# A change to a kernel

A Trainium2 kernel in raw Bass. Each change is traced through the code before it is run; then its result is given, and at the end why.

## The inputs

From the reference program:

~~~python
kernel_name = 'mk_flamingo_gated_d1_seqx_r8_68a506'
~~~

The reference program's inputs, by name, type and shape:

~~~text
x: float32 [8, 128, 256]
ctx_2048: float32 [8, 128, 256]
mask_Bx1x2048_fk1: float32 [8, 1, 256]
g_xattn: float32 [1]
g_ffn: float32 [1]
L0_xattn_Wq: float32 [128, 128]
L0_xattn_bq: float32 [128]
L0_xattn_Wk: float32 [128, 128]
L0_xattn_bk: float32 [128]
L0_xattn_Wv: float32 [128, 128]
L0_xattn_bv: float32 [128]
L0_ffn_W1: float32 [1024, 256]
L0_ffn_W2: float32 [256, 1024]
~~~

## The kernel

This version passes the check below. Parts that the changes do not touch are left out, as marked.

~~~python
from contextlib import ExitStack
import concourse.bass as bass
from concourse import mybir
F32 = mybir.dt.float32
BF16 = mybir.dt.bfloat16
F16 = mybir.dt.float16
ALU = mybir.AluOpType
ACT = mybir.ActivationFunctionType
AX_X = mybir.AxisListType.X
HD = 8
NEG = 1000000.0
EPS = 1e-5
ROUND = 1536.0
def gated_block(nc, x, ctx_in, mask, g_xattn, g_ffn, Wq, bq, Wk, bk, Wv, bv, W1, W2, out):
    B, C, T = x.shape
    H = C // HD
    FF = W1.shape[0]
    PAIRS = B // 2
# ... lines 19 to 25 stand in the diff
    NEG_FIRST = NEG * HD ** 0.5
    FC = FF // 128
    DC = T // 128
    PROBS = 4
    VEC = 3
    WN = FF * T
    VH = 32
    V_LEN = 2 * DC * H * VH
    O_COLS = (HP + 1) * HD
    with ExitStack() as ctx:
        def sb(name, shape, dt):
            return ctx.enter_context(nc.sbuf_tensor(name, shape, dt))
# ... lines 38 to 41 left out
        ps_exp = psum("ps_exp", [128, 2, 1024], F32)
        ps_max = psum("ps_max", [128, VEC, 512], F32)
        ps_pv = psum("ps_pv", [128, 512], F32)
        x_sb = sb("x_sb", [128, B, T], F32)
        c_sb = sb("c_sb", [128, PAIRS, 2 * T], F32)
        xn = sb("xn", [128, 2 * T], F32)
        mask_b = sb("mask_b", [128, B, T], F32)
        mask_t = sb("mask_t", [128, B, DC], F32)
        mask_s = sb("mask_s", [128, B, DC], F32)
# ... lines 51 to 59 stand in the diff
        row_by = sb("row_by", [128, 2], F32)
        k_mask0 = sb("k_mask0", [128, T], F32)
        bv_b = sb("bv_b", [128, 128], F32)
        gates = sb("gates", [128, 2], F32)
        tg = sb("tg", [128, 2], F32)
        ident = sb("ident", [128, 128], F32)
# ... lines 66 to 76 stand in the diff
        pv_sb = sb("pv_sb", [128, 2, T], F32)
        stats = sb("stats", [128, 2, 6], F32)
        mv = sb("mv", [128, 2, 2], F32)
        rstd = sb("rstd", [128, 2], F32)
        minus_half = sb("minus_half", [128, 2], F32)
        minus_one = sb("minus_one", [128, 1], F32)
        nmx = sb("nmx", [128, 4, DC, HP], F32)
        negm = sb("negm", [HP, T], F32)
# ... lines 85 to 93 left out
        w_nat = [sb(f"w{w + 1}_nat", [128, WN // 128], F32) for w in range(2)]
# ... lines 95 to 98 left out
        y = sb("y", [128, T], F32)
        yq = sb("yq", [128, T], F16)
# ... lines 101 to 111 stand in the diff
            ln2_stats y_ready y_max y_scale yq_ready tanh_done up_out h_max h_scale hq_ready stored
            w_sum w_scaled w_rounded w_quant w_copied dve pool""".split()
        S = {n: sem(n) for n in names}
# ... lines 115 to 134 stand in the diff
            return g % 2 == 1 and g < AHEAD
        MIX = ("q", "k", "shift", "y_turn", "h_turn")
# ... lines 137 to 148 left out
        exp_at = {u: n for n, u in enumerate(exp_order)}
        mix_order = [u for u in exp_order if u[0] in MIX]
        mix_at = {u: n for n, u in enumerate(mix_order)}
        FIRST_ORDER = [("k", 0), ("q", 0), ("k", 1), ("q", 1), ("k", 2), ("q", 2), ("k", 3), ("q", 3)]
        def first_bank(what, u):
            if u < 2:
                return {("k", 0): ps_pv[:], ("q", 0): ps_max[:, 2, :], ("k", 1): ps_exp[:, 1, 512:1024],
# ... lines 156 to 216 stand in the diff
            sp.wait_ge(S["stored"], 16 * B)
        @block.gpsimd
        def _(pool):
            n = [0]
            def link(ins):
                n[0] += 1
                ins.then_inc(S["pool"], 1)
                pool.wait_ge(S["pool"], n[0])
            def identity(eye):
# ... lines 226 to 254 stand in the diff
                nc.gpsimd.tensor_tensor(rows[:, 0, u, 0:T], rows[:, 0, u, 0:T], m, ALU.mult).then_inc(S["first_mask"], 1)
# ... lines 256 to 270 stand in the diff
                link(nc.gpsimd.affine_select(out=v, in_=v, compare_op=ALU.not_equal, fill=1.0, base=0,
                                             pattern=[[-16, 2], [-32, 4], [-1, HD]], channel_multiplier=1))
# ... lines 273 to 283 stand in the diff
                v = v_aug[:, p % 2, 16:16 + V_LEN].rearrange("s (i n) -> s i n", i=2 * DC)
                v = v.rearrange("s i (h d) -> s i h d", h=H)
                m = mask_s[:, 2 * p:2 * p + 2, :].rearrange("s b c -> s (b c)").unsqueeze(2).unsqueeze(3)
# ... lines 287 to 293 stand in the diff
                                                  rstd[:, i:i + 1], ALU.subtract, ALU.mult)
# ... lines 295 to 302 stand in the diff
                                        ALU.mult).then_inc(S["qk_ready"], 1)
            def normalise_y(b):
                pool.wait_ge(S["ln2_stats"], b + 1)
                link(inverse_std(mv2[:, 1:2], rstd2[:], minus_half[:, 0:1]))
                nc.gpsimd.tensor_scalar(y[:], x_sb[:, b, :], mv2[:, 0:1], rstd2[:], ALU.subtract, ALU.mult).then_inc(S["y_ready"], 1)
# ... lines 308 to 310 left out
            def quantise_y(b):
                at = [ys[:, b, i:i + 1] for i in range(4)]
                pool.wait_ge(S["y_max"], b + 1)
                quant_scale(at, 1e-5, 1.0 / 127.0)
                if b >= 1:
                    pool.wait_ge(S["exp_full"], exp_at[("y_turn", b - 1)] + 1)
# ... lines 317 to 326 stand in the diff
                    pool.wait_ge(S["exp_full"], exp_at[("h_turn", b - 1)] + 1)
                nc.gpsimd.tensor_scalar(hq[:], hb[:], at[3], ROUND, ALU.mult, ALU.add).then_inc(S["hq_ready"], 1)
# ... lines 329 to 338 stand in the diff
                        pair_normalise(i)
                    if what in ("k", "q"):
# ... lines 341 to 346 left out
                        quantise_y(i)
                    if what == "h_quant":
# ... lines 349 to 383 stand in the diff
                if p:
# ... lines 385 to 391 stand in the diff
                    act.wait_ge(S["w_sum"], i)
                nc.scalar.activation(hb[:], w_nat[i // 2][:, i % 2 * FF:(i % 2 + 1) * FF], ACT.Abs,
# ... lines 394 to 399 left out
            def copy_weights(w):
                n = exp_at[("w_turn", w)]
                act.wait_ge(S["exp_full"], n + 1)
                for half in range(2):
# ... lines 404 to 407 left out
                    else:
                        dst = w2T[:, 4 * half:4 * half + 4, :]
                        src = src.rearrange("f (c d) -> f c d", c=4)
                    nc.scalar.activation(dst, src, ACT.Copy, bias=-ROUND).then_inc(S["w_copied"], 1)
            for s in range(-AHEAD, LAST):
                if 0 <= s < SLOTS:
                    act.wait_ge(S["exp_full"], exp_at[("exp", s)] + 1)
                    if s >= PROBS:
# ... lines 416 to 423 stand in the diff
                    nc.scalar.activation(pv_sb[:, q // 2 % 2, :], ps_pv[:, 0:T], ACT.Copy).then_inc(S["pv_copied"], 1)
                for what, i in events(s):
                    if what in ("first2", "first3"):
                        evac_first("k", int(what[-1]))
# ... lines 428 to 434 stand in the diff
                        round_weights(i)
                    if what == "w_turn":
# ... lines 437 to 439 left out
                    if what in ("shift", "y_turn", "upa", "upb", "h_turn"):
                        n = exp_at[(what, i)]
                        bank = ps_exp[:, n % 2, :]
                        act.wait_ge(S["exp_full"], n + 1)
                    if what == "shift":
# ... lines 445 to 450 stand in the diff
                        nc.scalar.activation(yT[:], bank[:, 0:T // 2].bitcast(F16), ACT.Copy,
                                             bias=-ROUND).then_inc(S["mix_out"], 1)
# ... lines 453 to 458 left out
                    if what == "h_turn":
                        if i >= 1:
                            act.wait_ge(S["vec_full"], vec_at[("down", i - 1)] + 1)
                        nc.scalar.activation(hT[:], bank[:, 0:512].bitcast(F16), ACT.Copy, bias=-ROUND).then_inc(S["mix_out"], 1)
        @block.vector
        def _(dve):
            n = [0]
            def link(ins):
# ... lines 467 to 514 stand in the diff
                    dve.wait_ge(S["ld_bv"], 16)
                if p < 2:
                    dve.wait_ge(S["v_clear"], p + 1)
                else:
                    dve.wait_ge(S["pv_done"], QUADS // PAIRS * (p - 1))
                out_v = v_aug[:, p % 2, 16:16 + V_LEN].rearrange("s (i h d) -> s i h d", i=2 * DC, h=H)[:, :, :, 0:HD]
# ... lines 521 to 544 stand in the diff
                if g % 4 == 0 and n >= 4:
                    dve.wait_ge(S["exp_full"], exp_at[("shift", n - 4)] + 1)
# ... lines 547 to 591 left out
            def y_max(b):
                dve.wait_ge(S["y_ready"], b + 1)
                nc.vector.tensor_reduce(ys[:, b, 0:1], y[:], AX_X, ALU.max, apply_absolute_value=True).then_inc(S["y_max"], 1)
            def silu(b, half):
                at = exp_at[(("upa", "upb")[half], b)]
                here = slice(512 * half, 512 * half + 512)
# ... lines 598 to 606 stand in the diff
                dve.wait_ge(S["vec_full"], at + 1)
                nc.vector.scalar_tensor_tensor(out=x_sb[:, b, :], in0=ps_max[:, at % VEC, 0:T], scalar=hs[:, b, 4:5],
                                               in1=x_sb[:, b, :], op0=ALU.mult, op1=ALU.add).then_inc(S["vec_out"], 1)
            for s in range(-AHEAD, LAST):
# ... lines 611 to 618 left out
                for what, i in events(s):
# ... lines 620 to 635 left out
                    if what == "y_max":
                        y_max(i)
                    if what == "ha":
# ... lines 639 to 645 stand in the diff
        def _(pe):
            def turn_projection(what, loaded):
                pe.wait_ge(S[loaded], 16)
                nc.tensor.transpose(turn_bank[what][:, 0:128], wqkv[:, "qkv".index(what), :], ident[:]).then_inc(S["wT_ready"], 1)
            def project(what, p, bank):
                o = "qkv".index(what)
# ... lines 652 to 659 stand in the diff
                    if p:
                        pe.wait_ge(S["xn_ready"], p)
# ... lines 662 to 664 left out
                for j in range(2 * DC):
                    ins = nc.tensor.matmul(bank[:, j * 128:(j + 1) * 128], c_sb[:, p, j * 128:(j + 1) * 128],
                                           wT[:, 2, :], start=True, stop=True)
                return ins
            def project_first(what, u):
                o = "qk".index(what)
# ... lines 671 to 696 stand in the diff
                pe.wait_ge(S["ld_mflat"], 16)
                nc.tensor.transpose(turn_bank["m"][:, 0:B * DC], mflat[:], ident[0:16, 0:16]).then_inc(S["wT_ready"], 1)
            def take_vec(u):
# ... lines 700 to 705 stand in the diff
            def take_exp(u):
                n = exp_at[u]
                if n == 0:
                    pe.wait_ge(S["weights_T"], 2)
                elif n == 1:
                    pe.wait_ge(S["first_set"], 4)
                else:
                    what, i = exp_order[n - 2]
                    if what == "exp":
# ... lines 715 to 763 left out
            def attend(q, c):
                b, half = q // 4, q % 2
                if c == 0:
                    pe.wait_ge(S["exp_done"], 2 * q + 2)
                    pe.wait_ge(S["v_ready"], b // 2 + 1)
                    if half == 0 and q:
                        pe.wait_ge(S["pv_copied"], q // 2)
                for j in range(4):
                    h = 4 * (q % 4) + j
                    g = 2 * q + j // 2
                    o = (j % 2) * 512 + c * T
                    v0 = 16 + ((b % 2 * DC + c) * H + h) * VH - 16 * half
                    ins = nc.tensor.matmul(ps_pv[32 * j:32 * j + 32, 0:T], v_aug[:, b // 2 % 2, v0:v0 + 32],
                                           probs[:, g % PROBS, o:o + T], start=(half == 0 and c == 0), stop=(half == 1 and c == 1))
                if c == 1:
                    ins.then_inc(S["pv_done"], 1)
# ... lines 780 to 833 left out
            for s in range(-AHEAD, LAST):
# ... lines 835 to 843 left out
                for c in range(DC):
# ... lines 845 to 849 left out
                    if to_max:
                        for hh in range(2):
                            ins = max_scores(to_max[hh], g, hh, c)
                            if c == DC - 1:
                                ins.then_inc(S["vec_full"], 1)
                    if to_beside is not None:
                        for hh in range(2):
# ... lines 857 to 864 stand in the diff
                    if what == "first2":
                        pe.wait_ge(S["first_set"], 2)
                        project_first("k", 2)
                        project_first("q", 2)
                    if what == "first3":
                        pe.wait_ge(S["first_bias"], 2)
# ... lines 871 to 910 left out
~~~

## The check

Each version is built for the chip and then run in the instruction-level simulator with its race detector on. The run must end, and the outputs must be finite and agree with the reference within bounds. A version can fail by a data race, a semaphore race, a deadlock, NaN or inf, wrong values, a read of memory that it has not written, or a refusal by the build. The simulator fills memory that was never written with NaN and refuses most reads of bytes that still belong to an earlier tile.

## Change 1, to the kernel above

~~~diff
--- before.py
+++ after.py
@@ -19,7 +19,7 @@
     HP = H // 2
     SLOTS = B * HP
     QUADS = SLOTS // 2
-    AHEAD = 9
+    AHEAD = 7
     QH = H // 4
     MASK_ROW = HD
     SHIFT_ROW = HD + 1
@@ -51,9 +51,8 @@
         wqkv = sb("wqkv", [128, 3, 128], F32)
         wT = sb("wT", [128, 3, 128], F32)
         wT4 = sb("wT4", [128, 2, QH, 128], F32)
-        brow = sb("brow", [1, 2, QH, 128], F32)
-        brow_std = sb("brow_std", [1, 2, 128], F32)
-        unit = sb("unit", [1, 2], F32)
+        brow = sb("brow", [2 * QH, 128], F32)
+        brow_std = sb("brow_std", [2, 128], F32)
         biases = sb("biases", [128, 2 * QH + 2], F32)
         row_mask = sb("row_mask", [128, 1], F32)
         row_shift = sb("row_shift", [128, 1], F32)
@@ -66,11 +65,12 @@
         ident16 = sb("ident16", [128, 128], F16)
         ones = sb("ones", [128, 128], F32)
         sel = sb("sel", [128, O_COLS], F32)
-        q4 = sb("q4", [128, PAIRS, QH, 2 * T], F32)
-        k4 = sb("k4", [128, PAIRS, QH, 2 * T], F32)
+        q4 = sb("q4", [128, 2, QH, 2 * T], F32)
+        k4 = sb("k4", [128, 2, QH, 2 * T], F32)
         qk = sb("qk", [128, 2, 2 * T], F32)
         mrow = sb("mrow", [4, B * T], F32)
         one_t = sb("one_t", [4, 2 * T], F32)
+        zero_t = sb("zero_t", [4, 2 * T], F32)
         mflat = sb("mflat", [16, 128], F32)
         v_aug = sb("v_aug", [128, 2, V_LEN + VH], F32)
         probs = sb("probs", [128, PROBS, 1024], F32)
@@ -101,11 +101,11 @@
         yT = sb("yT", [128, T], BF16)
         ys = sb("ys", [128, B, 4], F32)
         hb = sb("hb", [128, FF], F32)
-        hs = sb("hs", [128, B, 5], F32)
+        hs = sb("hs", [128, B, 6], F32)
         hq = sb("hq", [128, FF], F16)
         hT = sb("hT", [128, FF], BF16)
-        names = """ld_x0 ld_x1 ld_x_rest ld_mask0 ld_mask_rest ld_mrow ld_mflat ld_wq ld_wk ld_wv ld_bias ld_bv ld_gates ld_w1 ld_w2
-            consts rows_clear rows_set mrow_ready wT_ready weights_T std_T v_T bias_std bias_full bias_ready mask_ready tg_ready
+        names = """ld_x0 ld_xe ld_x1 ld_x_rest ld_mask0 ld_mask1 ld_mask_rest ld_ce ld_mrow ld_mflat ld_wq ld_wk ld_wv ld_bias ld_bias_std ld_bv ld_gates ld_w1 ld_w2
+            consts rows_clear rows_set k_mask mrow_ready wT_ready weights_T std_T v_T bias_full bias_ready bias_std mask_ready tg_ready
             ln_stats rstd_ready xn_first xn_ready first_ready first_set first_bias first_mask qk_ready v_ready v_clear
             vec_full vec_out amax_out mix_out exp_full exp_done
             shift_in pv_done pv_copied
@@ -115,20 +115,21 @@
         ld_c = [sem(f"ctx_in{p}") for p in range(PAIRS)]
         qk_rows = [sem(f"qk_rows_in{p}") for p in range(PAIRS)]
         fixed_rows = [sem(f"fixed_rows_in{p}") for p in range(PAIRS)]
-        PAIR_EVENTS = {"clear": -16, "stats": -14, "xn": -12, "k": -10, "q": -9, "rows": -8}
-        FIRST_EVENTS = {"first2": -9, "k": -8, "first3": -7, "q": -7, "rows": -7, "turn_v": -6, "copy_v": -5, "v": -4}
-        V_AT = 8
-        HALF_EVENTS = {"shift": 5 - AHEAD}
-        ENTRY_EVENTS = {"att": 10, "back": 12, "y_max": 15, "y_quant": 15, "y_turn": 17, "upa": 18, "upb": 19, "ha": 19,
-                        "hb": 20, "h_quant": 20, "h_turn": 23, "down": 24}
-        W_EVENTS = {"w_sum0": 1, "w_sum1": 2, "w_sum2": 3, "w_sum3": 4, "w_total": 5, "w_round0": 6, "w_round1": 7,
-                    "w_clip0": 8, "w_round2": 8, "w_round3": 9, "w_turn0": 9, "w_clip1": 10, "w_turn1": 11}
-        LAST = HP * (B - 1) + 25
+        PAIR_EVENTS = {"fixed": -10, "stats": -10, "xn": -9, "k": -8, "rows_k": -7, "q": -6, "rows_q": -5}
+        FIRST_EVENTS = {"first2": -7, "k": -6, "q": -6, "first3": -5, "rows_k": -5, "rows_q": -5, "turn_v": -4, "copy_v": -4,
+                        "mrow": -4, "load_w": -4, "v": -3, "clear": -2}
+        V_AT = 3
+        HALF_EVENTS = {"shift": 4 - AHEAD}
+        ENTRY_EVENTS = {"att": 9, "back": 11, "y_max": 13, "y_quant": 13, "y_turn": 15, "upa": 16, "ha": 16, "ra": 17,
+                        "upb": 18, "hb": 18, "rb": 19, "h_quant": 19, "h_turn": 21, "down": 23}
+        W_EVENTS = {"w_sum0": 4, "w_sum1": 5, "w_sum2": 6, "w_sum3": 7, "w_total": 8, "w_round0": 9, "w_round1": 10,
+                    "w_clip0": 11, "w_round2": 11, "w_round3": 12, "w_turn0": 13, "w_clip1": 13, "w_turn1": 15}
+        LAST = HP * (B - 1) + 24
         def events(s):
-            use = [(w, 0) for w, at in FIRST_EVENTS.items() if s == at]
+            use = [(w, n) for n in range(2 * B) for w, at in HALF_EVENTS.items() if s == HP // 2 * n + at]
+            use += [(w, 0) for w, at in FIRST_EVENTS.items() if s == at]
             use += [(w, p) for p in range(1, PAIRS) for w, at in PAIR_EVENTS.items() if s == 16 * p - AHEAD + at]
             use += [("v", p) for p in range(1, PAIRS) if s == 16 * p - V_AT]
-            use += [(w, n) for n in range(2 * B) for w, at in HALF_EVENTS.items() if s == HP // 2 * n + at]
             use += [(w[:-1], int(w[-1])) if w[-1] in "0123" else (w, 0) for w, at in W_EVENTS.items() if s == at]
             return use + [(w, b) for b in range(B) for w, at in ENTRY_EVENTS.items() if s == HP * b + at]
         def beside(g):
@@ -156,61 +157,73 @@
                         ("q", 1): ps_exp[:, 1, 0:512]}[what, u][:, 0:T]
             return ps_pv[:, 0:T] if what == "k" else ps_pv[:, T:2 * T]
         turn_bank = {"k": ps_exp[:, 0, 0:512], "q": ps_exp[:, 0, 512:1024], "v": ps_pv[:], "m": ps_pv[:, 128:256]}
-        bias_bank = ps_exp[:, 1, 0:512]
+        bias_bank, std_bank = ps_max[:, 0, 0:2 * QH], ps_max[:, 1, 0:2]
         block = ctx.enter_context(nc.Block())
         def at_rows(rows, b, h):
-            return rows[32 * (h % 4):32 * (h % 4) + 32, b // 2, h // 4, (b % 2) * T:(b % 2 + 1) * T]
+            return rows[32 * (h % 4):32 * (h % 4) + 32, b // 2 % 2, h // 4, (b % 2) * T:(b % 2 + 1) * T]
         def columns(p):
             return slice(0 if p else T, 2 * T)
         @block.sync
         def _(sp):
-            sp.dma_start(mflat[:], mask.rearrange("b o (c s) -> (b o c) s", s=128)).then_inc(S["ld_mflat"], 16)
-            sp.dma_start(x_sb[:, 0:2, :], x[0:2].rearrange("b c t -> c b t")).then_inc(S["ld_x0"], 16)
-            sp.dma_start(wqkv[:, 1, :], Wk).then_inc(S["ld_wk"], 16)
-            sp.dma_start(wqkv[:, 0, :], Wq).then_inc(S["ld_wq"], 16)
+            def load_x(b0, b1, done):
+                sp.dma_start(x_sb[:, b0:b1, :], x[b0:b1].rearrange("b c t -> c b t")).then_inc(done, 16)
             def load_mask(b0, b1, done):
                 sp.dma_start(mask_b[:, b0:b1, :].rearrange("p b t -> p (b t)"),
                              mask[b0:b1].rearrange("b o t -> o (b t)").to_broadcast([128, (b1 - b0) * T])).then_inc(done, 16)
-            load_mask(0, 2, S["ld_mask0"])
-            sp.dma_start(mrow[:], mask.rearrange("b o t -> o (b t)").to_broadcast([4, B * T])).then_inc(S["ld_mrow"], 16)
-            sp.dma_start(wqkv[:, 2, :], Wv).then_inc(S["ld_wv"], 16)
-            sp.dma_start(x_sb[:, 2:4, :], x[2:4].rearrange("b c t -> c b t")).then_inc(S["ld_x1"], 16)
-            load_mask(2, B, S["ld_mask_rest"])
-            sp.dma_start(x_sb[:, 4:B, :], x[4:B].rearrange("b c t -> c b t")).then_inc(S["ld_x_rest"], 16)
-            for p in range(2, PAIRS):
+            def load_ctx(p):
                 sp.dma_start(c_sb[:, p, :].rearrange("c (b t) -> c b t", b=2),
                              ctx_in[2 * p:2 * p + 2].rearrange("b c t -> c b t")).then_inc(ld_c[p], 16)
             def fixed(p):
-                sp.wait_ge(S["rows_clear"], p + 1)
-                sp.wait_ge(S["mrow_ready"], 1)
+                if p < 2:
+                    sp.wait_ge(S["rows_clear"], p + 1)
+                else:
+                    sp.wait_ge(S["exp_full"], exp_at[("exp", 2 * HP * (p - 1) - 1)] + 1)
+                sp.wait_ge(S["mrow_ready"], 1 + (p > 0))
                 at, b0 = columns(p), 2 * p + 1 - (p > 0)
                 every = [4, QH, (2 * p + 2 - b0) * T]
                 of = mask[b0:2 * p + 2].rearrange("b o t -> o (b t)").unsqueeze(1)
-                sp.dma_start(q4[MASK_ROW::32, p, :, at], of.to_broadcast(every)).then_inc(fixed_rows[p], 16)
-                sp.dma_start(k4[MASK_ROW::32, p, :, at],
+                sp.dma_start(q4[MASK_ROW::32, p % 2, :, at], of.to_broadcast(every)).then_inc(fixed_rows[p], 16)
+                sp.dma_start(k4[MASK_ROW::32, p % 2, :, at],
                              mrow[:, b0 * T:(2 * p + 2) * T].unsqueeze(1).to_broadcast(every)).then_inc(fixed_rows[p], 16)
-                sp.dma_start(k4[SHIFT_ROW::32, p, :, at], one_t[:, at].unsqueeze(1).to_broadcast(every)).then_inc(fixed_rows[p], 16)
-            def qk_to_rows(p):
-                sp.wait_ge(S["rows_clear"], p + 1)
-                at = columns(p)
-                for o, rows in ((1, k4), (0, q4)):
-                    sp.wait_ge(S["qk_ready"], 2 * p + 2 - o)
-                    for j in range(4):
-                        sp.dma_start(rows[32 * j:32 * j + HD, p, :, at], qk[32 * j:32 * j + 32, o, at]).then_inc(qk_rows[p], 16)
-            def shift_rows(n):
-                sp.wait_ge(S["mix_out"], mix_at[("shift", n)] + 1)
-                b, u = n // 2, n % 2 * 2
-                dst = q4[SHIFT_ROW::32, b // 2, u:u + 2, (b % 2) * T:(b % 2 + 1) * T]
-                sp.dma_start(dst, negm[:]).then_inc(S["shift_in"], 16)
+                rows, of = (k4, one_t) if p < 2 else (q4, zero_t)
+                sp.dma_start(rows[SHIFT_ROW::32, p % 2, :, at], of[:, at].unsqueeze(1).to_broadcast(every)).then_inc(fixed_rows[p], 16)
+            def qk_to_rows(what, p):
+                at, o = columns(p), "qk".index(what)
+                rows = (q4, k4)[o]
+                sp.wait_ge(S["qk_ready"], 2 * p + 2 - o)
+                for j in range(4):
+                    sp.dma_start(rows[32 * j:32 * j + HD, p % 2, :, at], qk[32 * j:32 * j + 32, o, at]).then_inc(qk_rows[p], 16)
+            load_x(0, 1, S["ld_x0"])
+            sp.dma_start(wqkv[:, 1, :], Wk).then_inc(S["ld_wk"], 16)
+            load_mask(0, 1, S["ld_mask0"])
+            load_x(1, 2, S["ld_xe"])
+            sp.dma_start(mrow[:], mask.rearrange("b o t -> o (b t)").to_broadcast([4, B * T])).then_inc(S["ld_mrow"], 16)
+            load_mask(1, 2, S["ld_mask1"])
+            sp.dma_start(mflat[:], mask.rearrange("b o (c s) -> (b o c) s", s=128)).then_inc(S["ld_mflat"], 16)
+            sp.dma_start(wqkv[:, 2, :], Wv).then_inc(S["ld_wv"], 16)
+            for o, g in ((0, g_xattn), (1, g_ffn)):
+                sp.dma_start(gates[:, o:o + 1], g.rearrange("(o c) -> o c", o=1).to_broadcast([128, 1])).then_inc(S["ld_gates"], 16)
+            sp.dma_start(bv_b[:], bv.rearrange("(o c) -> o c", o=1).to_broadcast([128, 128])).then_inc(S["ld_bv"], 16)
             fixed(0)
+            load_x(2, 4, S["ld_x1"])
+            load_ctx(1)
+            load_mask(2, B, S["ld_mask_rest"])
+            load_x(4, B, S["ld_x_rest"])
+            for p in range(2, PAIRS):
+                load_ctx(p)
             for s in range(-AHEAD, SLOTS):
                 for what, n in events(s):
-                    if what == "clear":
+                    if what == "fixed":
                         fixed(n)
-                    if what == "rows":
-                        qk_to_rows(n)
-                    if what == "shift":
-                        shift_rows(n)
+                    if what == "rows_k":
+                        qk_to_rows("k", n)
+                    if what == "rows_q":
+                        qk_to_rows("q", n)
+                    if what == "load_w":
+                        sp.dma_start(w_nat[0].rearrange("p (c d) -> p c d", c=FC),
+                                     W1.rearrange("(c p) d -> p c d", p=128)).then_inc(S["ld_w1"], 16)
+                        sp.dma_start(w_nat[1].rearrange("p (a f) -> p a f", a=DC),
+                                     W2.rearrange("(a p) f -> p a f", p=128)).then_inc(S["ld_w2"], 16)
             for b in range(B):
                 sp.wait_ge(S["vec_out"], vec_at[("down", b)] + 1)
                 sp.dma_start(out[b], x_sb[:, b, :]).then_inc(S["stored"], 16)
@@ -226,29 +239,28 @@
                 link(nc.gpsimd.memset(eye[:], 0.0))
                 nc.gpsimd.affine_select(out=eye[:], in_=eye[:], compare_op=ALU.not_equal, fill=1.0, base=0,
                                         pattern=[[-1, 128]], channel_multiplier=1).then_inc(S["consts"], 1)
+            nc.gpsimd.memset(brow_std[:], 0.0)
+            link(nc.gpsimd.memset(brow[:], 0.0))
+            nc.gpsimd.memset(brow[:, MASK_ROW::32], 1.0)
+            nc.gpsimd.memset(brow[0:QH, SHIFT_ROW::32], 1.0).then_inc(S["consts"], 1)
             identity(ident)
-            link(nc.gpsimd.memset(brow[:], 0.0))
-            nc.gpsimd.memset(brow[:, :, :, MASK_ROW::32], 1.0)
-            nc.gpsimd.memset(brow[:, 1, :, SHIFT_ROW::32], 1.0)
-            nc.gpsimd.memset(unit[:, 0:1], HD ** -0.5)
-            nc.gpsimd.memset(unit[:, 1:2], 1.0).then_inc(S["consts"], 1)
             nc.gpsimd.memset(wT4[:], 0.0).then_inc(S["consts"], 1)
             nc.gpsimd.memset(minus_half[:], -0.5)
             nc.gpsimd.memset(one_t[:], 1.0)
+            nc.gpsimd.memset(zero_t[:], 0.0)
             def inverse_std(var, r, minus):
                 link(nc.gpsimd.tensor_scalar(r, var, EPS, None, ALU.add))
                 return nc.gpsimd.tensor_tensor(r, r, minus, ALU.pow)
+            def entry_std(i):
+                pool.wait_ge(S["ln_stats"], i + 1)
+                inverse_std(mv[:, i, 1:2], rstd[:, i:i + 1], minus_half[:, 0:1]).then_inc(S["rstd_ready"], 1)
             def pair_std(p):
-                pool.wait_ge(S["ln_stats"], p + 1)
+                pool.wait_ge(S["ln_stats"], p + 2)
                 if p == 1:
                     pool.wait_ge(S["xn_first"], 2)
                 if p >= 2:
                     pool.wait_ge(S["xn_ready"], p - 1)
                 inverse_std(mv[:, :, 1], rstd[:], minus_half[:]).then_inc(S["rstd_ready"], 1)
-            pair_std(0)
-            identity(ident16)
-            nc.gpsimd.memset(ones[:], 1.0).then_inc(S["consts"], 1)
-            nc.gpsimd.memset(minus_one[:], -1.0).then_inc(S["consts"], 1)
             def mask_first(what, u):
                 pool.wait_ge(S["first_bias"], FIRST_ORDER.index((what, u)) - 3)
                 rows, m = (q4, mask_b[:, 0, :]) if what == "q" else (k4, k_mask0[:])
@@ -256,15 +268,6 @@
             def clear_rows(p):
                 nc.gpsimd.memset(k4[:, p, :, columns(p)], 0.0)
                 nc.gpsimd.memset(q4[:, p, :, columns(p)], 0.0).then_inc(S["rows_clear"], 1)
-            clear_rows(0)
-            pool.wait_ge(S["rows_set"], 1)
-            for what, u in FIRST_ORDER[4:6]:
-                mask_first(what, u)
-            def rest_of_prologue():
-                for what, u in FIRST_ORDER[6:]:
-                    mask_first(what, u)
-                set_sel()
-                clear_v()
             def set_sel():
                 link(nc.gpsimd.memset(sel[:], 0.0))
                 v = sel[:, 0:HP * HD].rearrange("p (i j d) -> p i j d", i=2, j=4)
@@ -273,11 +276,18 @@
                 v = sel[:, HP * HD:O_COLS].rearrange("p (i j) -> p i j", i=2)
                 nc.gpsimd.affine_select(out=v, in_=v, compare_op=ALU.not_equal, fill=1.0, base=-HD,
                                         pattern=[[-16, 2], [-32, 4]], channel_multiplier=1).then_inc(S["consts"], 1)
-            def clear_v():
-                for i in range(2):
-                    link(nc.gpsimd.memset(v_aug[:, i], 0.0))
-                    ins = nc.gpsimd.memset(v_aug[:, i, 16:16 + V_LEN].rearrange("s (n d) -> s n d", d=VH)[:, :, HD:HD + 1], 1.0)
-                    ins.then_inc(S["v_clear"], 1)
+            def clear_v(i):
+                link(nc.gpsimd.memset(v_aug[:, i], 0.0))
+                ins = nc.gpsimd.memset(v_aug[:, i, 16:16 + V_LEN].rearrange("s (n d) -> s n d", d=VH)[:, :, HD:HD + 1], 1.0)
+                ins.then_inc(S["v_clear"], 1)
+            clear_rows(0)
+            for i in range(2):
+                entry_std(i)
+            pool.wait_ge(S["xn_first"], 2)
+            identity(ident16)
+            nc.gpsimd.memset(ones[:], 1.0).then_inc(S["consts"], 1)
+            nc.gpsimd.memset(minus_one[:], -1.0).then_inc(S["consts"], 1)
+            clear_v(0)
             def mask_v(p):
                 pool.wait_ge(S["mask_ready"], 1)
                 pool.wait_ge(S["vec_out"], vec_at[("v", p)] + 1)
@@ -287,7 +297,7 @@
                 v = v[:, :, :, 0:HD]
                 nc.gpsimd.tensor_tensor(v, v, m.to_broadcast([128, 2 * DC, H, HD]), ALU.mult).then_inc(S["v_ready"], 1)
             def pair_normalise(p):
-                pool.wait_ge(S["rstd_ready"], p + 1)
+                pool.wait_ge(S["rstd_ready"], p + 2)
                 pool.wait_ge(S["exp_full"], exp_at[("q", p - 1)] + 1)
                 for i in range(2):
                     ins = nc.gpsimd.tensor_scalar(xn[:, i * T:(i + 1) * T], x_sb[:, 2 * p + i, :], mv[:, i, 0:1],
@@ -295,8 +305,8 @@
                 ins.then_inc(S["xn_ready"], 1)
             def mask_qk(what, p):
                 o = "qk".index(what)
-                if p == 1:
-                    pool.wait_ge(S["ld_mask_rest"], 16)
+                if p < 2:
+                    pool.wait_ge(S["ld_mask_rest"] if p else S["ld_mask1"], 16)
                 pool.wait_ge(S["mix_out"], mix_at[(what, p)] + 1)
                 at, b0 = columns(p), 2 * p + 1 - (p > 0)
                 nc.gpsimd.tensor_tensor(qk[:, o, at], qk[:, o, at], mask_b[:, b0:2 * p + 2, :].rearrange("p b t -> p (b t)"),
@@ -317,10 +327,11 @@
                 nc.gpsimd.tensor_scalar(yq[:], y[:], at[2], ROUND, ALU.mult, ALU.add).then_inc(S["yq_ready"], 1)
                 nc.gpsimd.tensor_scalar(at[3], at[1], half_mean[:], None, ALU.mult).then_inc(S["y_scale"], 1)
             def quantise_h(b):
-                at = [hs[:, b, i:i + 1] for i in range(5)]
+                at = [hs[:, b, i:i + 1] for i in range(6)]
                 step = ys[:, b, 3:4]
-                pool.wait_ge(S["h_max"], b + 1)
-                link(nc.gpsimd.tensor_scalar(at[1], at[0], step, 1e-5, ALU.mult, ALU.max))
+                pool.wait_ge(S["h_max"], 2 * b + 2)
+                link(nc.gpsimd.tensor_scalar(at[1], at[0], at[5], step, ALU.max, ALU.mult))
+                link(nc.gpsimd.tensor_scalar(at[1], at[1], 1e-5, None, ALU.max))
                 link(nc.gpsimd.tensor_tensor(at[2], at[1], minus_one[:], ALU.pow))
                 link(nc.gpsimd.tensor_scalar(at[3], at[2], step, 127.0, ALU.mult, ALU.mult))
                 if b >= 1:
@@ -329,10 +340,13 @@
                 nc.gpsimd.tensor_scalar(at[4], at[1], gate_mean[:], None, ALU.mult).then_inc(S["h_scale"], 1)
             for s in range(-AHEAD, LAST):
                 for what, i in events(s):
-                    if what == "first3":
-                        rest_of_prologue()
+                    if what in ("first2", "first3"):
+                        mask_first("k", int(what[-1]))
+                        mask_first("q", int(what[-1]))
                     if what == "clear":
-                        clear_rows(i)
+                        clear_rows(1)
+                        clear_v(1)
+                        set_sel()
                     if what == "stats":
                         pair_std(i)
                     if what == "xn":
@@ -349,35 +363,54 @@
                         quantise_h(i)
         @block.scalar
         def _(act):
-            def load_ctx(p):
-                act.dma_start(c_sb[:, p, :].rearrange("c (b t) -> c b t", b=2),
-                              ctx_in[2 * p:2 * p + 2].rearrange("b c t -> c b t")).then_inc(ld_c[p], 16)
-            load_ctx(0)
+            def load_entry(b, done):
+                act.dma_start(c_sb[:, b // 2, b % 2 * T:(b % 2 + 1) * T], ctx_in[b]).then_inc(done, 16)
+            load_entry(0, ld_c[0])
+            act.dma_start(wqkv[:, 0, :], Wq).then_inc(S["ld_wq"], 16)
+            act.wait_ge(S["consts"], 1)
+            for o, bvec in ((1, bk), (0, bq)):
+                act.dma_start(brow[QH * (1 - o):QH * (2 - o), :].rearrange("u (j r) -> u j r", j=4)[:, :, 0:HD],
+                              bvec.rearrange("(u j d) -> u j d", u=QH, d=HD)).then_inc(S["ld_bias"], 16)
             act.wait_ge(S["consts"], 2)
+            nc.scalar.activation(tg[:], ident[:, 0:2], ACT.Tanh).then_inc(S["tg_ready"], 1)
             for o, bvec in ((1, bk), (0, bq)):
-                act.dma_start(brow[:, o, :, :].rearrange("p u (j r) -> p (u j) r", j=4)[:, :, 0:HD],
-                              bvec.rearrange("(o n d) -> o n d", o=1, d=HD)).then_inc(S["ld_bias"], 16)
-            act.dma_start(bv_b[:], bv.rearrange("(o c) -> o c", o=1).to_broadcast([128, 128])).then_inc(S["ld_bv"], 16)
-            for o, g in ((0, g_xattn), (1, g_ffn)):
-                act.dma_start(gates[:, o:o + 1], g.rearrange("(o c) -> o c", o=1).to_broadcast([128, 1])).then_inc(S["ld_gates"], 16)
-            load_ctx(1)
-            act.dma_start(w_nat[0].rearrange("p (c d) -> p c d", c=FC),
-                          W1.rearrange("(c p) d -> p c d", p=128)).then_inc(S["ld_w1"], 16)
-            act.dma_start(w_nat[1].rearrange("p (a f) -> p a f", a=DC),
-                          W2.rearrange("(a p) f -> p a f", p=128)).then_inc(S["ld_w2"], 16)
-            act.wait_ge(S["ld_bias"], 32)
-            for o in range(2):
-                nc.scalar.activation(brow_std[:, o, :].rearrange("p (j d u) -> p u j d", j=4, u=QH),
-                                     brow[:, o, :, :].rearrange("p u (j r) -> p u j r", j=4)[:, :, :, 0:HD],
-                                     ACT.Copy).then_inc(S["bias_std"], 1)
+                act.dma_start(brow_std[1 - o:2 - o, :].rearrange("o (jd u) -> o jd u", u=QH),
+                              bvec.rearrange("(o u jd) -> o jd u", o=1, u=QH), allow_slow_non_contiguous=True).then_inc(S["ld_bias_std"], 16)
+            load_entry(1, S["ld_ce"])
+            def turn_q():
+                act.wait_ge(S["consts"], 3)
+                act.wait_ge(S["wT_ready"], 2)
+                src = turn_bank["q"][:, 0:128].rearrange("c (u j d) -> c u j d", u=QH, j=4)
+                dst = wT4[:, 0, :, :].rearrange("c u (j r) -> c u j r", j=4)[:, :, :, 0:HD]
+                nc.scalar.activation(dst, src, ACT.Copy, scale=HD ** -0.5).then_inc(S["weights_T"], 1)
+            def std_weights():
+                act.wait_ge(S["weights_T"], 2)
+                for o in (1, 0):
+                    src = wT4[:, o, :, :].rearrange("c u (j r) -> c u j r", j=4)[:, :, :, 0:HD]
+                    dst = wT[:, o, :].rearrange("c (j d u) -> c u j d", j=4, u=QH)
+                    nc.scalar.activation(dst, src, ACT.Copy).then_inc(S["std_T"], 1)
+            def std_biases():
+                act.wait_ge(S["bias_full"], 2)
+                for o in (1, 0):
+                    ins = nc.scalar.activation(biases[:, 2 * QH + 1 - o:2 * QH + 2 - o], std_bank[:, 1 - o:2 - o], ACT.Copy,
+                                               scale=1.0 if o else HD ** -0.5)
+                ins.then_inc(S["bias_std"], 1)
+            turn_q()
+            act.wait_ge(S["ld_mask0"], 16)
+            act.wait_ge(S["rows_set"], 1)
+            nc.scalar.activation(k_mask0[:], mask_b[:, 0, :], ACT.Identity, bias=row_by[:, 1:2],
+                                 scale=row_by[:, 0:1]).then_inc(S["k_mask"], 1)
             act.wait_ge(S["ld_mrow"], 16)
-            nc.scalar.activation(mrow[:], mrow[:], ACT.Copy, bias=-NEG, scale=NEG).then_inc(S["mrow_ready"], 1)
+            nc.scalar.activation(mrow[:, T:2 * T], mrow[:, T:2 * T], ACT.Copy, bias=-NEG, scale=NEG).then_inc(S["mrow_ready"], 1)
+            std_weights()
+            std_biases()
             def evac_first(what, u):
                 o = "qk".index(what)
                 act.wait_ge(S["first_ready"], 2 * u + 2)
                 nc.scalar.activation((k4 if o else q4)[:, 0, u, 0:T], first_bank(what, u), ACT.Identity,
-                                     bias=biases[:, QH * o + u:QH * o + u + 1]).then_inc(S["first_bias"], 1)
+                                     bias=biases[:, QH * (1 - o) + u:QH * (1 - o) + u + 1]).then_inc(S["first_bias"], 1)
             act.wait_ge(S["bias_ready"], 1)
+            act.wait_ge(S["bias_std"], 1)
             def add_bias(what, p):
                 o, n = "qk".index(what), exp_at[(what, p)]
                 act.wait_ge(S["exp_full"], n + 1)
@@ -385,7 +418,7 @@
                     act.wait_ge(qk_rows[p - 1], 16 * 8)
                 at = columns(p)
                 nc.scalar.activation(qk[:, o, at], ps_exp[:, n % 2, at], ACT.Identity,
-                                     bias=biases[:, 2 * QH + o:2 * QH + o + 1]).then_inc(S["mix_out"], 1)
+                                     bias=biases[:, 2 * QH + 1 - o:2 * QH + 2 - o]).then_inc(S["mix_out"], 1)
             def sum_weights(i):
                 act.wait_ge(S["ld_w2"] if i >= 2 else S["ld_w1"], 16)
                 if i:
@@ -416,8 +449,8 @@
                         act.wait_ge(S["pv_done"], (s - PROBS) // 2 + 1)
                     nc.scalar.activation(probs[:, s % PROBS, :], ps_exp[:, exp_at[("exp", s)] % 2, :],
                                          ACT.Exp).then_inc(S["exp_done"], 1)
-                if s >= 5 and s % 4 == 1 and s < SLOTS + 2:
-                    q = (s - 3) // 2
+                if s >= 4 and s % 4 == 0 and s <= SLOTS:
+                    q = (s - 2) // 2
                     act.wait_ge(S["pv_done"], q + 1)
                     if q // 4:
                         act.wait_ge(S["vec_full"], vec_at[("att", q // 4 - 1)] + 1)
@@ -428,7 +461,11 @@
                         evac_first("q", int(what[-1]))
                     if what == "turn_v":
                         act.wait_ge(S["ld_gates"], 32)
+                        act.wait_ge(S["tg_ready"], 1)
                         nc.scalar.activation(tg[:], gates[:], ACT.Tanh).then_inc(S["tg_ready"], 1)
+                    if what == "mrow":
+                        nc.scalar.activation(mrow[:, 2 * T:], mrow[:, 2 * T:], ACT.Copy, bias=-NEG,
+                                             scale=NEG).then_inc(S["mrow_ready"], 1)
                     if what == "w_sum":
                         sum_weights(i)
                     if what == "w_round":
@@ -445,6 +482,10 @@
                         if i >= 1:
                             act.wait_ge(S["shift_in"], 16 * i)
                         nc.scalar.activation(negm[:], bank[0:HP, 0:T], ACT.Copy).then_inc(S["mix_out"], 1)
+                        act.wait_ge(S["mix_out"], mix_at[("shift", i)] + 1)
+                        b, u = i // 2, i % 2 * 2
+                        act.dma_start(q4[SHIFT_ROW::32, b // 2 % 2, u:u + 2, (b % 2) * T:(b % 2 + 1) * T],
+                                      negm[:]).then_inc(S["shift_in"], 16)
                     if what == "y_turn":
                         if i >= 1:
                             act.wait_ge(S["exp_full"], exp_at[("upb", i - 1)] + 1)
@@ -467,48 +508,42 @@
                 n[0] += 1
                 ins.then_inc(S["dve"], 1)
                 dve.wait_ge(S["dve"], n[0])
+            def entry_stats(i):
+                dve.wait_ge(S["ld_xe"] if i else S["ld_x0"], 16)
+                link(nc.vector.bn_stats(stats[:, i, :], x_sb[:, i, :]))
+                nc.vector.bn_aggr(mv[:, i, :], stats[:, i, :]).then_inc(S["ln_stats"], 1)
             def pair_stats(p):
-                dve.wait_ge(S["ld_x_rest"] if p >= 2 else S["ld_x1"] if p else S["ld_x0"], 16)
+                dve.wait_ge(S["ld_x_rest"] if p >= 2 else S["ld_x1"], 16)
                 if p >= 2:
                     dve.wait_ge(S["xn_ready"], p - 1)
                 for i in range(2):
                     link(nc.vector.bn_stats(stats[:, i, :], x_sb[:, 2 * p + i, :]))
                 nc.vector.bn_aggr(mv[:, 0, :], stats[:, 0, :])
                 nc.vector.bn_aggr(mv[:, 1, :], stats[:, 1, :]).then_inc(S["ln_stats"], 1)
-            dve.wait_ge(S["consts"], 1)
+            dve.wait_ge(S["consts"], 2)
             nc.vector.tensor_reduce(row_mask[:], ident[:, MASK_ROW::32], AX_X, ALU.add)
             link(nc.vector.tensor_reduce(row_shift[:], ident[:, SHIFT_ROW::32], AX_X, ALU.add))
             link(nc.vector.tensor_scalar(row_by[:, 0:1], row_mask[:], NEG_FIRST - 1.0, 1.0, ALU.mult, ALU.add))
             nc.vector.tensor_tensor(row_by[:, 0:1], row_by[:, 0:1], row_shift[:], ALU.subtract)
             nc.vector.scalar_tensor_tensor(out=row_by[:, 1:2], in0=row_mask[:], scalar=-NEG_FIRST, in1=row_shift[:],
-                                           op0=ALU.mult, op1=ALU.add)
-            pair_stats(0)
-            def turn_projection(o):
-                dve.wait_ge(S["wT_ready"], (2, 1, 4)[o])
-                src = turn_bank["qkv"[o]][:, 0:128]
-                if o < 2:
-                    by = HD ** -0.5 if o == 0 else 1.0
-                    src = src.rearrange("c (u j d) -> c u j d", u=QH, j=4)
-                    dst = wT4[:, o, :, :].rearrange("c u (j r) -> c u j r", j=4)[:, :, :, 0:HD]
-                    nc.vector.tensor_scalar(dst, src, by, None, ALU.mult).then_inc(S["weights_T"], 1)
-                else:
-                    nc.vector.tensor_copy(wT[:, 2, :], src).then_inc(S["v_T"], 1)
-            def std_weights():
-                for o in (1, 0):
-                    src = wT4[:, o, :, :].rearrange("c u (j r) -> c u j r", j=4)[:, :, :, 0:HD]
-                    dst = wT[:, o, :].rearrange("c (j d u) -> c u j d", j=4, u=QH)
-                    nc.vector.tensor_copy(dst, src).then_inc(S["std_T"], 1)
-            def normalise_first():
-                dve.wait_ge(S["rstd_ready"], 1)
-                for i in range(2):
-                    nc.vector.tensor_scalar(xn[:, i * T:(i + 1) * T], x_sb[:, i, :], mv[:, i, 0:1],
-                                            rstd[:, i:i + 1], ALU.subtract, ALU.mult).then_inc(S["xn_first"], 1)
+                                           op0=ALU.mult, op1=ALU.add).then_inc(S["rows_set"], 1)
+            entry_stats(0)
+            def turn_k():
+                dve.wait_ge(S["consts"], 3)
+                dve.wait_ge(S["wT_ready"], 1)
+                src = turn_bank["k"][:, 0:128].rearrange("c (u j d) -> c u j d", u=QH, j=4)
+                dst = wT4[:, 1, :, :].rearrange("c u (j r) -> c u j r", j=4)[:, :, :, 0:HD]
+                nc.vector.tensor_copy(dst, src).then_inc(S["weights_T"], 1)
+            def normalise_first(i):
+                dve.wait_ge(S["rstd_ready"], i + 1)
+                nc.vector.tensor_scalar(xn[:, i * T:(i + 1) * T], x_sb[:, i, :], mv[:, i, 0:1],
+                                        rstd[:, i:i + 1], ALU.subtract, ALU.mult).then_inc(S["xn_first"], 1)
             def set_first(what, u):
                 o = "qk".index(what)
                 dve.wait_ge(S["first_ready"], FIRST_ORDER.index((what, u)) + 1)
                 rows, m = (k4, k_mask0[:]) if o else (q4, mask_b[:, 0, :])
                 nc.vector.scalar_tensor_tensor(out=rows[:, 0, u, 0:T], in0=first_bank(what, u),
-                                               scalar=biases[:, QH * o + u:QH * o + u + 1],
+                                               scalar=biases[:, QH * (1 - o) + u:QH * (1 - o) + u + 1],
                                                in1=m, op0=ALU.add, op1=ALU.mult).then_inc(S["first_set"], 1)
             def add_bias_v(p, src):
                 if p == 0:
@@ -521,24 +556,23 @@
                 in_v = src.rearrange("s (i h d) -> s i h d", i=2 * DC, h=H)
                 bias = bv_b[:].rearrange("s (i h d) -> s i h d", i=1, h=H).to_broadcast([128, 2 * DC, H, HD])
                 nc.vector.tensor_tensor(out_v, in_v, bias, ALU.add).then_inc(S["vec_out"], 1)
-            dve.wait_ge(S["consts"], 3)
-            turn_projection(1)
-            turn_projection(0)
+            turn_k()
+            entry_stats(1)
+            normalise_first(0)
+            dve.wait_ge(S["bias_full"], 1)
+            nc.vector.tensor_copy(biases[:, 0:QH], bias_bank[:, 0:QH])
+            nc.vector.tensor_scalar(biases[:, QH:2 * QH], bias_bank[:, QH:2 * QH], HD ** -0.5, None, ALU.mult).then_inc(S["bias_ready"], 1)
+            normalise_first(1)
+            dve.wait_ge(S["bias_ready"], 1)
             dve.wait_ge(S["ld_mask0"], 16)
-            nc.vector.tensor_scalar(k_mask0[:], mask_b[:, 0, :], row_by[:, 0:1], row_by[:, 1:2],
-                                    ALU.mult, ALU.add).then_inc(S["rows_set"], 1)
-            normalise_first()
-            dve.wait_ge(S["bias_full"], 2 * QH + 2)
-            nc.vector.tensor_copy(biases[:], bias_bank[:, 0:2 * QH + 2]).then_inc(S["bias_ready"], 1)
-            dve.wait_ge(S["bias_ready"], 1)
-            dve.wait_ge(S["rows_set"], 1)
+            dve.wait_ge(S["k_mask"], 1)
             for what, u in FIRST_ORDER[0:4]:
                 set_first(what, u)
-            std_weights()
             def copy_v():
-                turn_projection(2)
+                dve.wait_ge(S["wT_ready"], 4)
+                nc.vector.tensor_copy(wT[:, 2, :], turn_bank["v"][:, 0:128]).then_inc(S["v_T"], 1)
                 link(nc.vector.tensor_copy(mask_t[:].rearrange("s b c -> s (b c)"), turn_bank["m"][:, 0:B * DC]))
-                dve.wait_ge(S["tg_ready"], 1)
+                dve.wait_ge(S["tg_ready"], 2)
                 nc.vector.tensor_scalar(mask_s[:], mask_t[:], tg[:, 0:1], None, ALU.mult).then_inc(S["mask_ready"], 1)
             def half_free(g):
                 n = g // 4
@@ -598,9 +632,10 @@
                 dve.wait_ge(S["tanh_done"], 2 * b + half + 1)
                 nc.vector.scalar_tensor_tensor(out=hb[:, here], in0=hb[:, here], scalar=1.0, in1=ps_exp[:, at % 2, 0:512],
                                                op0=ALU.add, op1=ALU.mult).then_inc(S["up_out"], 1)
-            def silu_max(b):
-                dve.wait_ge(S["up_out"], 2 * b + 2)
-                nc.vector.tensor_reduce(hs[:, b, 0:1], hb[:], AX_X, ALU.max, apply_absolute_value=True).then_inc(S["h_max"], 1)
+            def silu_max(b, half):
+                dve.wait_ge(S["up_out"], 2 * b + half + 1)
+                nc.vector.tensor_reduce(hs[:, b, 5 * half:5 * half + 1], hb[:, 512 * half:512 * half + 512], AX_X, ALU.max,
+                                        apply_absolute_value=True).then_inc(S["h_max"], 1)
             def add_ffn(b):
                 at = vec_at[("down", b)]
                 dve.wait_ge(S["h_scale"], b + 1)
@@ -639,7 +674,8 @@
                         silu(i, 0)
                     if what == "hb":
                         silu(i, 1)
-                        silu_max(i)
+                    if what in ("ra", "rb"):
+                        silu_max(i, int(what == "rb"))
                     if what == "down":
                         add_ffn(i)
         @block.tensor
@@ -652,8 +688,12 @@
                 at = columns(p)
                 if what != "q":
                     pe.wait_ge(ld_c[p], 16)
+                    if p == 0:
+                        pe.wait_ge(S["ld_ce"], 16)
                 if what in "kq" and p == 0:
                     pe.wait_ge(S["std_T"], 2 - o)
+                if what == "q" and p == 0:
+                    pe.wait_ge(S["xn_first"], 2)
                 if what == "v" and p == 0:
                     pe.wait_ge(S["v_T"], 1)
                 if what == "q":
@@ -671,26 +711,18 @@
                 pe.wait_ge(S["weights_T"], 2 - o)
                 if what == "q":
                     pe.wait_ge(S["xn_first"], 1)
-                if (what, u) == ("q", 1):
-                    pe.wait_ge(S["bias_ready"], 1)
                 nc.tensor.matmul(first_bank(what, u), wT4[:, o, u, :], c_sb[:, 0, 0:T] if o else xn[:, 0:T],
                                  start=True, stop=True).then_inc(S["first_ready"], 1)
-            def turn_biases():
-                pe.wait_ge(S["ld_bias"], 32)
-                for o in range(2):
-                    for u in range(QH):
-                        nc.tensor.matmul(bias_bank[:, QH * o + u:QH * o + u + 1], brow[:, o, u, :], unit[:, o:o + 1],
-                                         start=True, stop=True).then_inc(S["bias_full"], 1)
-                    pe.wait_ge(S["bias_std"], o + 1)
-                    nc.tensor.matmul(bias_bank[:, 2 * QH + o:2 * QH + o + 1], brow_std[:, o, :], unit[:, o:o + 1],
-                                     start=True, stop=True).then_inc(S["bias_full"], 1)
-            pe.wait_ge(S["consts"], 1)
+            pe.wait_ge(S["consts"], 2)
             turn_projection("k", "ld_wk")
             turn_projection("q", "ld_wq")
-            turn_biases()
+            pe.wait_ge(S["ld_bias"], 32)
+            nc.tensor.transpose(bias_bank, brow[:], ident[0:2 * QH, 0:2 * QH]).then_inc(S["bias_full"], 1)
             pe.wait_ge(ld_c[0], 16)
             for what, u in FIRST_ORDER[0:4]:
                 project_first(what, u)
+            pe.wait_ge(S["ld_bias_std"], 32)
+            nc.tensor.transpose(std_bank, brow_std[:], ident[0:2, 0:2]).then_inc(S["bias_full"], 1)
             def turn_v():
                 pe.wait_ge(S["first_bias"], 4)
                 turn_projection("v", "ld_wv")
@@ -700,6 +732,8 @@
                 n = vec_at[u]
                 if n >= VEC:
                     pe.wait_ge(S["vec_out"], n - VEC + 1)
+                elif n == 1:
+                    pe.wait_ge(S["bias_std"], 1)
                 elif n == 2:
                     pe.wait_ge(S["first_set"], 2)
                 return ps_max[:, n % VEC, :]
@@ -857,8 +891,9 @@
                             ins = max_scores(to_beside[:, 512 * hh:512 * hh + 512], g + 1, hh, c)
                         if c == DC - 1:
                             ins.then_inc(S["exp_full"], 1)
-                if 2 <= s < SLOTS + 2:
-                    attend(s // 2 - 1, s % 2)
+                if s % 2 == 0 and 2 <= s <= SLOTS:
+                    attend(s // 2 - 1, 0)
+                    attend(s // 2 - 1, 1)
                 for what, i in events(s):
                     if what == "w_total":
                         weight_totals()
~~~

### Trace

1. Hunks in order.
- AHEAD goes from 9 to 7.
- brow becomes [8,128], brow_std becomes [2,128], and unit is dropped.
- q4/k4 keep two pair slots instead of PAIRS; zero_t is added.
- hs gets 6 columns.
- New names: ld_xe, ld_mask1, ld_ce, ld_bias_std, k_mask.
- The event tables are re-timed, and "fixed", "rows_k", "rows_q", "ra", "rb", "mrow" and "load_w" are added.
- bias_bank and std_bank move to ps_max banks 0 and 1.
- SP: loads are split, fixed(p) reuses slots, and shift DMAs leave SP.
- Pool: prologue is reordered, with entry_std, clear_v(i) and a six-column quantise_h.
- ACT: turn_q, std_weights, std_biases, k_mask0, mrow in two parts, and shift DMAs.
- DVE: entry_stats, turn_k, per-entry normalise_first, silu_max per half.
- PE: biases by transpose, and attend issues both chunks at even s.

2. Slot reuse in q4/k4. With C=128, H=16 and HP=8, pair p-2 ends at score slot 2*HP*(p-1)-1, which is 15 for p=2. SP waits `exp_at[("exp", 2 * HP * (p - 1) - 1)] + 1` before the fixed DMAs. The later qk_to_rows(p) on the same SP stream therefore also follows that wait. For p=0 and 1, "rows_clear" is waited in fixed(p), and fixed(1) comes at s=16-7-10=-1, before rows_k at s=2. Does the shift row carry old values? For p>=2, `(q4, zero_t)` rewrites it to zero. The k4 shift row stays 1, including in entry 0, where brow gives 1 and k_mask0 gives 0*mask+1. Three DMAs still bring fixed_rows to 48. This closes.

3. mrow. The first activation scales T:2T and raises mrow_ready to 1; the event at -4 scales 2T: and raises it to 2. fixed(0) reads only entry 1 and waits for 1; fixed(1) waits for `1 + (p > 0)` = 2. Both increments come from ACT in order. This closes.

4. Statistics counts. entry_stats(0), entry_stats(1) and pair_stats(p) give ln_stats 1, 2 and p+2, all from DVE; Pool waits i+1 and p+2. rstd_ready runs 1, 2, p+2 from Pool, and pair_normalise waits p+2. pair_std(1) overwrites rstd only after xn_first 2. This closes.

5. consts. Pool increments for brow (1), ident (2) and wT4 (3). ACT's bias DMAs wait for 1, DVE and PE wait for 2 before using ident, and turn_k and turn_q both wait for 3 before writing wT4. All producers are Pool. This closes.

6. Biases. k occupies brow rows 0:4 and q rows 4:8, so `QH * (1 - o) + u` selects k at 0..3 and q at 4..7. The q part is scaled by HD ** -0.5 on evacuation, as unit did before. The transposes wait for ld_bias 32 and ld_bias_std 32, the full totals of two DMAs each. DVE waits bias_full 1 and ACT waits 2, on ps_max banks 0 and 1, separate banks. take_vec's `elif n == 1` waits for bias_std before bank 1 is reused. DVE reads bias_bank before set_first, which fills the rows that the first scores use. No fault follows from these lines.

7. Turned weights. Previously DVE did turn_projection(1) then turn_projection(0), so weights_T=1 meant k and weights_T=2 meant q. Now there are two producers:
- DVE turn_k: `nc.vector.tensor_copy(dst, src).then_inc(S["weights_T"], 1)`, writing wT4[:, 1], after waits on consts 3 and wT_ready 1.
- ACT turn_q: `nc.scalar.activation(dst, src, ACT.Copy, scale=HD ** -0.5).then_inc(S["weights_T"], 1)`, writing wT4[:, 0], after waits on consts 3 and wT_ready 2.

PE's project_first is unchanged here: `pe.wait_ge(S["weights_T"], 2 - o)`. For ("k", 0), o=1, so the wait is for 1, and the matmul reads wT4[:, 1, 0, :].

8. Can ACT's increment meet that wait for 1? ACT needs wT_ready 2, which PE raises after the q transpose; that orders ACT after both PE transposes, not after DVE's copy. DVE reaches turn_k only behind entry_stats(0), which waits ld_x0 16. ACT has no wait on x. With a late x load, DVE is still waiting while PE finishes both transposes and ACT finishes turn_q; weights_T is then 1 with the k rows of wT4 not copied. The Trainium skill's overview page states that engines run in parallel and synchronize only through semaphores, so instruction position gives no order between DVE and ACT.

9. Does another PE wait close it? Between the transposes and project_first, PE waits on ld_wk, ld_wq, ld_bias 32 and ld_c[0] 16. All are DMA completions; none follows turn_k. ACT before turn_q waits on consts and issues DMAs; none of those waits follows turn_k. k_mask0 needs rows_set, but sits after turn_q. So the two increments are unordered, and the wait for 1 can be met by either. In that schedule PE would read wT4[:, 1] holding only zeros from Pool's memset, or race with the copy.

10. Other uses of weights_T. project_first("q", u), std_weights and take_exp all wait for 2, the full total, so they are sound. Only the k wait for 1 is ambiguous, and it is met in FIRST_ORDER[0:4], in the prologue.

11. Remaining places. turn_bank "k" and "q" are ps_exp columns 0:512 and 512:1024 of half 0, different banks, so DVE and ACT reading together do not collide. tg_ready is raised twice, both by ACT, and copy_v now waits for 2. h_max reaches 2*b+2 from DVE alone, and quantise_h waits for that total. The shift DMA on ACT waits for its own mix_out count before reading negm, and the next write waits shift_in 16*i. attend raises pv_done once per q after both chunks, and ACT's evacuation at s=4 gives q=1 and waits pv_done 2. PE issues attend(1, ·) at s=4, and the exp it needs is slot 3, so no cycle shows in the printed lines. SBUF use falls with q4/k4.

12. The earliest fault met is in the prologue: weights_T now has two unordered producers, and PE's wait for 1 does not identify which one has finished. It holds whatever the timing, since no printed edge orders turn_k with turn_q. The same hole is a data race on wT4[:, 1], but its origin and first form is the semaphore wait that different increments can meet. The forecast is a semaphore race; the main doubt is whether the detector names it as a data race, or stays silent because turn_k happens to finish first.

Verdict before the run: it fails with a semaphore race (chance of passing: 9 in 100).

### Result

The version failed with a semaphore race.

~~~text
SemaphoreRace: Activation (I-486) increments semaphore 125:weights_T from 1 to 2 and is not ordered after PE (I-1537)'s wait for it >= 1, which can be met by DVE (I-989) (incremented it to 1) and also by this update: on hardware the wait may pass after either.
~~~

## Trying a fix

Steps 7 to 9 found this fault. DVE (I-989) is the increment in `turn_k`, Activation (I-486) the one in `turn_q`, and PE (I-1537) waits for 1 in `project_first`. ACT needs an order after DVE's increment; a wait in `turn_q` supplies it while both copies keep their engines.

~~~diff
--- before.py
+++ after.py
@@ -381,4 +381,5 @@
                 act.wait_ge(S["consts"], 3)
                 act.wait_ge(S["wT_ready"], 2)
+                act.wait_ge(S["weights_T"], 1)
                 src = turn_bank["q"][:, 0:128].rearrange("c (u j d) -> c u j d", u=QH, j=4)
                 dst = wT4[:, 0, :, :].rearrange("c u (j r) -> c u j r", j=4)[:, :, :, 0:HD]
~~~

Only DVE can now supply the first count, and ACT's increment follows the increment that PE's wait counted, so the wait for 1 means the k rows. No cycle shows: `turn_k` needs `ld_x0`, consts and the k transpose, none of which follows `turn_q`. The waits for 2 stay full totals. The main risk is a second fault in the re-timed events, whose `exp_order` and score lines are partly left out. Chance of passing: 77 in 100.

The patched version passed the check.

The run confirms the order: ACT's `weights_T` increment now follows the DVE increment that PE's wait for 1 counts; the patched version was not run on a chip. The patch cures the fault but adds more order than needed, since the q copy reads nothing of `turn_k`. The overlap of the two copies is given up, and `turn_q` now stands behind `ld_x0`. A wait for 2 in `project_first` would hold the k projection instead.

## Why change 1 failed

The deciding rule is that a wait for at least a count is refused when an increment it did not count is ordered neither after the wait nor after the increments it counted, and can meet the wait in place of one of them. The message names the three parts: the wait of PE, the counted increment of DVE and the uncounted one of Activation. Before the change, one producer protected it: DVE ran `turn_projection(1)` before `turn_projection(0)`, so 1 meant k. A chip could be harmed with a late x load, as step 8 describes; that order was not run.

The trace in hindsight. The forecast was right, and steps 7 to 9 decided it. One slip is in step 9: "Between the transposes and project_first, PE waits on ld_wk, ld_wq". The `ld_wk` wait precedes the first transpose and the `ld_wq` wait the second; only the waits on `ld_bias` and `ld_c[0]` stand between the transposes and `project_first`. The conclusion survives. Step 12's doubt is settled: the checker objected although DVE incremented first. The `wT4[:, 1]` race it named is closed in the patched version, where a count of 1 can come from DVE alone. Step 11's "no cycle shows" was limited to the printed lines; the patched version's run settles the rest for the simulator.

To carry over. When a change moves one of several increments of a shared semaphore to another engine, check every wait for less than the full total: it says which producer finished only if each increment that it does not count, and that can meet the wait in place of a counted one, is ordered after the wait or after the increments that it counts.
